# Five gather buffers instead of three in the second layer's edge loop, with three DVE scratch tiles moved into the spare part of edge_t

A Trainium2 kernel in raw Bass, reviewed for correctness before it was run.

## The reference

~~~python
import numpy as np
import jax
import jax.numpy as jnp
def _softmax(x, axis=-1):
    return jax.nn.softmax(x, axis=axis)
def _gelu(x):
    return jax.nn.gelu(x, approximate=True)
def _silu(x):
    return jax.nn.silu(x)
def _sigmoid(x):
    return jax.nn.sigmoid(x)
def _layernorm(x, axis=-1, eps=1e-05):
    m = jnp.mean(x, axis=axis, keepdims=True)
    v = jnp.var(x, axis=axis, keepdims=True)
    return (x - m) / jnp.sqrt(v + eps)
def _scatter_add(tgt, idx, src, axis=0):
    return tgt.at[idx].add(src)
def _segment_sum(src, seg, n):
    return jax.ops.segment_sum(src, seg, n)
kernel_name = 'mk_gnn_resnorm_d2_gnn_r8_bd3a6d'
def setup_inputs(seed: int=0):
    np.random.seed(seed)
    _w = jnp.asarray
    def _rec_inputs():
        import jax
        import jax.numpy as jnp
        _gk = jax.random.key(seed)
        x = -0.0005121 + 1.001 * jax.random.normal(jax.random.fold_in(_gk, 1), (12500, 32), jnp.float32)
        src = jax.random.randint(jax.random.fold_in(_gk, 2), (400000,), 0, 12500, jnp.int32)
        dst = jnp.minimum((12500 * jax.random.uniform(jax.random.fold_in(_gk, 3), (400000,)) ** 2.0).astype(jnp.int32), 99999)
        _o = jnp.argsort(dst, stable=True)
        src = src[_o]
        dst = dst[_o]
        edge_attr_2 = jax.random.uniform(jax.random.fold_in(_gk, 11), (400000, 2), jnp.float32, 0.0, 1)
        edge_attr_3 = 0.000844983 + 0.999762 * jax.random.normal(jax.random.fold_in(_gk, 12), (400000, 3), jnp.float32)
        edge_weight = jax.random.uniform(jax.random.fold_in(_gk, 14), (400000,), jnp.float32, 0.0, 1)
        return (x, src, dst, edge_attr_2, edge_attr_3, edge_weight)
    x, src, dst, edge_attr_2, edge_attr_3, edge_weight = _rec_inputs()
    def _L0_gnn_setup():
        import jax, jax.numpy as jnp
        import numpy as np
        N_NODES = 12500
        N_EDGES = 400000
        IN_CH = 32
        OUT_CH = 32
        DIM = 2
        KSIZE = 3
        def _basis(pseudo):
            p = jnp.clip(pseudo, 0.0, 1.0)
            grid = jnp.linspace(0.0, 1.0, KSIZE, dtype=p.dtype)
            dist = jnp.abs(p[:, :, None] - grid[None, None, :])
            b = jnp.maximum(1.0 - dist * (KSIZE - 1), 0.0)
            basis = jnp.einsum('ea,eb->eab', b[:, 0], b[:, 1])
            return basis.reshape(p.shape[0], -1)
        key = jax.random.key(seed)
        k1, k2, k3, k4, k5, k6 = jax.random.split(key, 6)
        x = jax.random.normal(k1, (N_NODES, IN_CH), dtype=jnp.float32)
        pseudo = jax.random.uniform(k2, (N_EDGES, DIM), dtype=jnp.float32)
        weight = jax.random.normal(k3, (KSIZE * KSIZE, IN_CH, OUT_CH), dtype=jnp.float32) / np.sqrt(IN_CH)
        root_w = jax.random.normal(k4, (OUT_CH, IN_CH), dtype=jnp.float32) / np.sqrt(IN_CH)
        root_b = jax.random.normal(k5, (OUT_CH,), dtype=jnp.float32) * 0.01
        edge_index = jax.random.randint(k6, (2, N_EDGES), 0, N_NODES, dtype=jnp.int64)
        return {'x': x, 'pseudo': pseudo, 'weight': weight, 'root_w': root_w, 'root_b': root_b, 'edge_index': edge_index}
    _L0_gnn_all = _L0_gnn_setup()
    _L0_gnn_in = {k: v for k, v in _L0_gnn_all.items() if k in ('weight', 'root_w', 'root_b')}
    del _L0_gnn_all
    def _L1_gnn_setup():
        import jax, jax.numpy as jnp
        import numpy as np
        from math import factorial, pi, sqrt
        MUL = 8
        RS = [(MUL, 0), (MUL, 1)]
        N_NODES = 2500
        N_EDGES = 80000
        FEAT_DIM = sum((m * (2 * l + 1) for m, l in RS))
        R_DIM = sum((mo * mi * (2 * min(lo, li) + 1) for mo, lo in RS for mi, li in RS))
        HIDDEN = 64
        def _cg(j1, j2, j3, m1, m2, m3):
            if m1 + m2 != m3:
                return 0.0
            f = factorial
            pre = sqrt((2 * j3 + 1) * f(j3 + j1 - j2) * f(j3 - j1 + j2) * f(j1 + j2 - j3) / f(j1 + j2 + j3 + 1))
            pre *= sqrt(f(j3 + m3) * f(j3 - m3) * f(j1 - m1) * f(j1 + m1) * f(j2 - m2) * f(j2 + m2))
            kmin = max(0, j2 - j3 - m1, j1 - j3 + m2)
            kmax = min(j1 + j2 - j3, j1 - m1, j2 + m2)
            s = 0.0
            for k in range(kmin, kmax + 1):
                s += (-1) ** k / (f(k) * f(j1 + j2 - j3 - k) * f(j1 - m1 - k) * f(j2 + m2 - k) * f(j3 - j2 + m1 + k) * f(j3 - j1 - m2 + k))
            return pre * s
        def _w3j_complex(l1, l2, l3):
            w = np.zeros((2 * l1 + 1, 2 * l2 + 1, 2 * l3 + 1))
            for m1 in range(-l1, l1 + 1):
                for m2 in range(-l2, l2 + 1):
                    m3 = -(m1 + m2)
                    if abs(m3) <= l3:
                        w[m1 + l1, m2 + l2, m3 + l3] = (-1) ** (l1 - l2 - m3) / sqrt(2 * l3 + 1) * _cg(l1, l2, l3, m1, m2, -m3)
            return w
        def _A(l):
            A = np.zeros((2 * l + 1, 2 * l + 1), dtype=complex)
            A[l, l] = 1.0
            for m in range(1, l + 1):
                A[l + m, l + m] = (-1) ** m / sqrt(2)
                A[l + m, l - m] = 1.0 / sqrt(2)
                A[l - m, l - m] = 1j / sqrt(2)
                A[l - m, l + m] = -1j * (-1) ** m / sqrt(2)
            return A
        def real_w3j(l1, l2, l3):
            wc = _w3j_complex(l1, l2, l3).astype(complex)
            wr = np.einsum('abc,ma,nb,oc->mno', wc, _A(l1).conj(), _A(l2).conj(), _A(l3).conj())
            i = int(np.argmax(np.abs(wr)))
            ph = wr.flat[i] / abs(wr.flat[i])
            wr = wr / ph
            assert np.abs(wr.imag).max() < 1e-10
            return np.real(wr).astype(np.float32)
        _W3J = {}
        for _mo, _lo in RS:
            for _mi, _li in RS:
                for _lf in range(abs(_lo - _li), _lo + _li + 1):
                    if (_lo, _lf, _li) not in _W3J:
                        _W3J[_lo, _lf, _li] = jnp.asarray(real_w3j(_lo, _lf, _li))
        _NORM = []
        for _mo, _lo in RS:
            _num = sum((mi * (2 * min(_lo, li) + 1) for mi, li in RS))
            _NORM.append(sqrt(4.0 * pi) * sqrt(2.0 * _lo + 1.0) / sqrt(_num))
        _F_OFFS = [0] + list(np.cumsum([mi * (2 * li + 1) for mi, li in RS]))
        def spherical_harmonics(rel_vec):
            r = rel_vec / jnp.linalg.norm(rel_vec, axis=-1, keepdims=True)
            x, y, z = (r[:, 0], r[:, 1], r[:, 2])
            y0 = jnp.full_like(x, 0.5 / sqrt(pi))[:, None]
            c1 = sqrt(3.0 / (4.0 * pi))
            y1 = c1 * jnp.stack([y, z, x], axis=-1)
            c2a = 0.5 * sqrt(15.0 / pi)
            c2b = 0.25 * sqrt(5.0 / pi)
            c2c = 0.25 * sqrt(15.0 / pi)
            y2 = jnp.stack([c2a * x * y, c2a * y * z, c2b * (3.0 * z * z - 1.0), c2a * x * z, c2c * (x * x - y * y)], axis=-1)
            return jnp.concatenate([y0, y1, y2], axis=-1)
        key = jax.random.key(seed)
        ks = jax.random.split(key, 6)
        features = jax.random.normal(ks[0], (N_NODES, FEAT_DIM), dtype=jnp.float32)
        abs_distances = jax.random.uniform(ks[1], (N_EDGES,), dtype=jnp.float32, minval=0.1, maxval=1.0)
        rel_vec = jax.random.normal(ks[2], (N_EDGES, 3), dtype=jnp.float32)
        edge_index = jax.random.randint(ks[3], (2, N_EDGES), 0, N_NODES, dtype=jnp.int32)
        w1 = jax.random.normal(ks[4], (1, HIDDEN), dtype=jnp.float32)
        b1 = jnp.zeros((HIDDEN,), jnp.float32)
        w2 = jax.random.normal(ks[5], (HIDDEN, R_DIM), dtype=jnp.float32) / sqrt(HIDDEN)
        b2 = jnp.zeros((R_DIM,), jnp.float32)
        return {'features': features, 'abs_distances': abs_distances, 'rel_vec': rel_vec, 'edge_index': edge_index, 'w1': w1, 'b1': b1, 'w2': w2, 'b2': b2}
    _L1_gnn_all = _L1_gnn_setup()
    _L1_gnn_in = {k: v for k, v in _L1_gnn_all.items() if k in ('w1', 'b1', 'w2', 'b2')}
    del _L1_gnn_all
    return {'x': x, 'src': src, 'dst': dst, 'edge_attr_2': edge_attr_2, 'edge_attr_3': edge_attr_3, 'edge_weight': edge_weight, 'L0_gnn_weight': _L0_gnn_in['weight'], 'L0_gnn_root_w': _L0_gnn_in['root_w'], 'L0_gnn_root_b': _L0_gnn_in['root_b'], 'L1_gnn_w1': _L1_gnn_in['w1'], 'L1_gnn_b1': _L1_gnn_in['b1'], 'L1_gnn_w2': _L1_gnn_in['w2'], 'L1_gnn_b2': _L1_gnn_in['b2']}
def reference(x, src, dst, edge_attr_2, edge_attr_3, edge_weight, L0_gnn_weight, L0_gnn_root_w, L0_gnn_root_b, L1_gnn_w1, L1_gnn_b1, L1_gnn_w2, L1_gnn_b2):
    import jax
    import jax.numpy as jnp
    def _L0_gnn_ref(x, pseudo, weight, root_w, root_b, edge_index):
        import jax, jax.numpy as jnp
        import numpy as np
        N_NODES = 12500
        N_EDGES = 400000
        IN_CH = 32
        OUT_CH = 32
        DIM = 2
        KSIZE = 3
        def _basis(pseudo):
            p = jnp.clip(pseudo, 0.0, 1.0)
            grid = jnp.linspace(0.0, 1.0, KSIZE, dtype=p.dtype)
            dist = jnp.abs(p[:, :, None] - grid[None, None, :])
            b = jnp.maximum(1.0 - dist * (KSIZE - 1), 0.0)
            basis = jnp.einsum('ea,eb->eab', b[:, 0], b[:, 1])
            return basis.reshape(p.shape[0], -1)
        row, col = (edge_index[0], edge_index[1])
        basis = _basis(pseudo)
        messages = jnp.einsum('ek,ei,kio->eo', basis, x[row], weight)
        out = jnp.zeros((x.shape[0], weight.shape[2]), dtype=x.dtype).at[col].add(messages)
        degree = jnp.zeros((x.shape[0],), dtype=x.dtype).at[col].add(jnp.ones_like(col, dtype=x.dtype))
        out = out / jnp.maximum(degree, 1.0)[:, None]
        out = out + x @ root_w.T + root_b
        return out
    def _L1_gnn_ref(features, abs_distances, rel_vec, edge_index, w1, b1, w2, b2):
        import jax, jax.numpy as jnp
        import numpy as np
        from math import factorial, pi, sqrt
        MUL = 8
        RS = [(MUL, 0), (MUL, 1)]
        N_NODES = 2500
        N_EDGES = 80000
        FEAT_DIM = sum((m * (2 * l + 1) for m, l in RS))
        R_DIM = sum((mo * mi * (2 * min(lo, li) + 1) for mo, lo in RS for mi, li in RS))
        HIDDEN = 64
        def _cg(j1, j2, j3, m1, m2, m3):
            if m1 + m2 != m3:
                return 0.0
            f = factorial
            pre = sqrt((2 * j3 + 1) * f(j3 + j1 - j2) * f(j3 - j1 + j2) * f(j1 + j2 - j3) / f(j1 + j2 + j3 + 1))
            pre *= sqrt(f(j3 + m3) * f(j3 - m3) * f(j1 - m1) * f(j1 + m1) * f(j2 - m2) * f(j2 + m2))
            kmin = max(0, j2 - j3 - m1, j1 - j3 + m2)
            kmax = min(j1 + j2 - j3, j1 - m1, j2 + m2)
            s = 0.0
            for k in range(kmin, kmax + 1):
                s += (-1) ** k / (f(k) * f(j1 + j2 - j3 - k) * f(j1 - m1 - k) * f(j2 + m2 - k) * f(j3 - j2 + m1 + k) * f(j3 - j1 - m2 + k))
            return pre * s
        def _w3j_complex(l1, l2, l3):
            w = np.zeros((2 * l1 + 1, 2 * l2 + 1, 2 * l3 + 1))
            for m1 in range(-l1, l1 + 1):
                for m2 in range(-l2, l2 + 1):
                    m3 = -(m1 + m2)
                    if abs(m3) <= l3:
                        w[m1 + l1, m2 + l2, m3 + l3] = (-1) ** (l1 - l2 - m3) / sqrt(2 * l3 + 1) * _cg(l1, l2, l3, m1, m2, -m3)
            return w
        def _A(l):
            A = np.zeros((2 * l + 1, 2 * l + 1), dtype=complex)
            A[l, l] = 1.0
            for m in range(1, l + 1):
                A[l + m, l + m] = (-1) ** m / sqrt(2)
                A[l + m, l - m] = 1.0 / sqrt(2)
                A[l - m, l - m] = 1j / sqrt(2)
                A[l - m, l + m] = -1j * (-1) ** m / sqrt(2)
            return A
        def real_w3j(l1, l2, l3):
            wc = _w3j_complex(l1, l2, l3).astype(complex)
            wr = np.einsum('abc,ma,nb,oc->mno', wc, _A(l1).conj(), _A(l2).conj(), _A(l3).conj())
            i = int(np.argmax(np.abs(wr)))
            ph = wr.flat[i] / abs(wr.flat[i])
            wr = wr / ph
            assert np.abs(wr.imag).max() < 1e-10
            return np.real(wr).astype(np.float32)
        _W3J = {}
        for _mo, _lo in RS:
            for _mi, _li in RS:
                for _lf in range(abs(_lo - _li), _lo + _li + 1):
                    if (_lo, _lf, _li) not in _W3J:
                        _W3J[_lo, _lf, _li] = jnp.asarray(real_w3j(_lo, _lf, _li))
        _NORM = []
        for _mo, _lo in RS:
            _num = sum((mi * (2 * min(_lo, li) + 1) for mi, li in RS))
            _NORM.append(sqrt(4.0 * pi) * sqrt(2.0 * _lo + 1.0) / sqrt(_num))
        _F_OFFS = [0] + list(np.cumsum([mi * (2 * li + 1) for mi, li in RS]))
        def spherical_harmonics(rel_vec):
            r = rel_vec / jnp.linalg.norm(rel_vec, axis=-1, keepdims=True)
            x, y, z = (r[:, 0], r[:, 1], r[:, 2])
            y0 = jnp.full_like(x, 0.5 / sqrt(pi))[:, None]
            c1 = sqrt(3.0 / (4.0 * pi))
            y1 = c1 * jnp.stack([y, z, x], axis=-1)
            c2a = 0.5 * sqrt(15.0 / pi)
            c2b = 0.25 * sqrt(5.0 / pi)
            c2c = 0.25 * sqrt(15.0 / pi)
            y2 = jnp.stack([c2a * x * y, c2a * y * z, c2b * (3.0 * z * z - 1.0), c2a * x * z, c2c * (x * x - y * y)], axis=-1)
            return jnp.concatenate([y0, y1, y2], axis=-1)
        src, dst = (edge_index[0], edge_index[1])
        R = jax.nn.relu(abs_distances[:, None] @ w1 + b1) @ w2 + b2
        Y = spherical_harmonics(rel_vec)
        Fj = features[src]
        E = Fj.shape[0]
        msg_blocks = []
        r_off = 0
        for i, (mo, lo) in enumerate(RS):
            acc = jnp.zeros((E, mo, 2 * lo + 1), dtype=features.dtype)
            for j, (mi, li) in enumerate(RS):
                n_lf = 2 * min(lo, li) + 1
                sz = mo * mi * n_lf
                Rb = R[:, r_off:r_off + sz].reshape(E, mo, mi, n_lf)
                r_off += sz
                Fb = Fj[:, _F_OFFS[j]:_F_OFFS[j + 1]].reshape(E, mi, 2 * li + 1)
                for k, lf in enumerate(range(abs(lo - li), lo + li + 1)):
                    C = _W3J[lo, lf, li]
                    Yf = Y[:, lf * lf:(lf + 1) * (lf + 1)]
                    acc = acc + _NORM[i] * jnp.einsum('euv,ef,evi,ofi->euo', Rb[..., k], Yf, Fb, C)
            msg_blocks.append(acc.reshape(E, -1))
        msg = jnp.concatenate(msg_blocks, axis=-1)
        out = jnp.zeros((features.shape[0], msg.shape[1]), dtype=features.dtype)
        out = out.at[dst].add(msg)
        return out
    edge_index = jnp.stack([src, dst])
    x = _layernorm(x + _L0_gnn_ref(x, edge_attr_2, L0_gnn_weight, L0_gnn_root_w, L0_gnn_root_b, edge_index), axis=-1)
    x = _layernorm(x + _L1_gnn_ref(x, edge_weight, edge_attr_3, edge_index, L1_gnn_w1, L1_gnn_b1, L1_gnn_w2, L1_gnn_b2), axis=-1)
    return x
_drawn_inputs = setup_inputs
def setup_inputs(seed=0):
    import zlib
    import numpy as np
    out = dict(_drawn_inputs(seed))
    spreads = {'L1_gnn_b1': (0.0, 0.1), 'L1_gnn_b2': (0.0, 0.1)}
    factors = {}
    for name, (base, spread) in spreads.items():
        noise = np.random.default_rng([zlib.crc32(name.encode()), seed]).standard_normal(out[name].shape)
        drawn = base * np.exp(spread * noise) if base else spread * noise
        out[name] = jnp.asarray(drawn.astype(out[name].dtype))
    for name, factor in factors.items():
        out[name] = (out[name] * factor).astype(out[name].dtype)
    return out
~~~

## The kernel before

This version passed the check below.

Parts that the change does not touch are left out, as marked.

~~~python
from contextlib import ExitStack
import concourse.bass as bass
from concourse import mybir
ALU = mybir.AluOpType
ACT = mybir.ActivationFunctionType
F32 = mybir.dt.float32
I32 = mybir.dt.int32
AX_X = mybir.AxisListType.X
P = 128
N = 12500
E = 400000
C = 32
T = E // P
G = 5
U = 5
B = T // (G * U)
TPP = 25
PL = T // TPP
WINDOW = 64
NP, NJ = 125, 100
TW = 6
HID = 64
R = 384
MUL = 8
ROW = 96
EPS = 1e-5
SLOTS = 3
CREDIT = U
SLOT = [u % SLOTS for u in range(U)]
AGO = [u - max(w for w in range(u - U, u) if SLOT[w % U] == SLOT[u]) for u in range(U)]
# ... lines 31 to 34 left out
def done(g, u):
    return g * U + (u + 1)
def freed(g, u):
    return g * U + (u - AGO[u] + 1 + CREDIT)
def filled(g, u, each):
    same = [w for w in range(U) if SLOT[w] == SLOT[u]]
    return g * (len(same) * each) + (same.index(u) + 1) * each
def build_program(nc, x, src, dst, edge_attr_2, edge_attr_3, edge_weight, weight0, root_w, root_b,
                  w1, b1, w2, b2, out):
    spans_dram = nc.dram_tensor("spans_dram", (PL, TW), F32).ap()
    table_dram = nc.dram_tensor("table_dram", (N, ROW), F32).ap()
    with ExitStack() as whole:
        def sbuf(name, shape, dtype=F32, scope=whole):
            return scope.enter_context(nc.sbuf_tensor(name, shape, dtype))
# ... lines 49 to 67 left out
def prepare_edges(nc, keep, x, src, dst, edge_attr_2, spans_dram):
# ... lines 69 to 71 left out
    with ExitStack() as ctx:
        def sbuf(name, shape, dtype=F32):
            return ctx.enter_context(nc.sbuf_tensor(name, shape, dtype))
        def sem(name):
            return ctx.enter_context(nc.semaphore(name))
# ... lines 77 to 85 left out
        turn = [ctx.enter_context(nc.psum_tensor(f"turn{n}", [P, 4, P], F32)) for n in range(4)]
# ... lines 87 to 103 left out
        @block.gpsimd
        def _(pool):
            pool.memset(ident[:, :], 0.0).then_inc(ident_made, 1)
            pool.wait_ge(ident_made, 1)
            pool.affine_select(out=ident[:, :], in_=ident[:, :], compare_op=ALU.not_equal, fill=1.0, base=0,
                               pattern=[[-1, P]], channel_multiplier=1).then_inc(ident_made, 1)
            pool.iota(keep["iota"][:, :], [[1, WINDOW]], base=0, channel_multiplier=0,
                      allow_small_or_imprecise_dtypes=True).then_inc(iota_made, 1)
        @block.scalar
# ... lines 113 to 116 left out
        def _(pe):
            pe.wait_ge(ident_made, 2)
            for n, (what, k0, width) in enumerate(groups):
                if what == "src":
                    pe.wait_ge(src_cast, 1)
# ... lines 122 to 125 left out
                if n >= 4:
                    pe.wait_ge(turn_used, n - 3)
                for k in range(width):
                    t = k0 + k
                    block_in = {"src": src_f[:, t * P:(t + 1) * P], "dst": dst_f[:, t * P:(t + 1) * P],
# ... lines 131 to 134 left out
        def _(dve):
# ... lines 136 to 151 left out
            target = {"src": src_t[:, :], "dst": rel_t[:, :], "p0": pos[:, 0, :], "p1": pos[:, 1, :]}
            for n, (what, k0, width) in enumerate(groups):
                dve.wait_ge(turned, n + 1)
                to = target[what].rearrange("e (p k) -> e k p", k=TPP)[:, k0:k0 + width, :]
                dve.tensor_copy(to, turn[n % 4][:, 0:width, 0:PL]).then_inc(turn_used, 1)
            dve.wait_ge(turn_used, len(groups))
            link(dve.tensor_scalar(pos[:, :, :], pos[:, :, :], 0.0, 1.0, ALU.max, ALU.min))
            link(dve.tensor_scalar(pos[:, :, :], pos[:, :, :], 2.0, -1.0, ALU.mult, ALU.add))
            factors = edge_t[:, :].rearrange("e (t c) -> e t c", c=6)
            for c in range(2):
                dve.tensor_scalar(factors[:, :, 3 * c], pos[:, c, :], -1.0, 0.0, ALU.mult, ALU.max)
                link(dve.tensor_scalar(factors[:, :, 3 * c + 2], pos[:, c, :], 0.0, None, ALU.max))
                link(dve.tensor_tensor(factors[:, :, 3 * c + 1], factors[:, :, 3 * c], factors[:, :, 3 * c + 2], ALU.add))
                link(dve.tensor_scalar(factors[:, :, 3 * c + 1], factors[:, :, 3 * c + 1], -1.0, 1.0, ALU.mult, ALU.add))
# ... lines 166 to 168 left out
                rel = rel_t[:, :].rearrange("e (b m t) -> e b m t", m=U, t=G)[:, :, m, :]
                dve.tensor_tensor(rel, rel, first[:, :, m:m + 1].to_broadcast([P, B, G]), ALU.subtract)
            link(dve.tensor_reduce(widest[:, :], first[0:1, :, U], AX_X, ALU.max))
            link(dve.tensor_copy(keep["span_i"][:, :], widest[:, :]))
def load_passes(eng, keep):
    return eng.value_load(keep["span_i"][0:1, 0:1], min_val=0, max_val=N - 1) // WINDOW + 1
def start_passes(dve, keep, step, steps):
    dve.tensor_scalar(keep["window"][:, :], keep["iota"][:, :], -float(WINDOW), None, ALU.add)
    dve.tensor_scalar(keep["base_now"][:, :], keep["base_f"][0:1, :], -float(WINDOW), None, ALU.add).then_inc(step, 1)
    dve.wait_ge(step, steps + 1)
    return steps + 1
def next_pass(dve, keep, step, before):
    dve.tensor_scalar(keep["window"][:, :], keep["window"][:, :], float(WINDOW), None, ALU.add)
    dve.tensor_scalar(keep["base_now"][:, :], keep["base_now"][:, :], float(WINDOW), None, ALU.add).then_inc(step, 1)
    dve.wait_ge(step, before + 1)
    dve.tensor_scalar(keep["base_i"][:, :].rearrange("o (b u) -> o b u", u=U),
                      keep["base_now"][:, :].rearrange("o (b w) -> o b w", w=TW)[:, :, 0:U], float(N), None, ALU.min).then_inc(step, 1)
    dve.wait_ge(step, before + 2)
def load_offsets(nc, keep, first, n=U):
    row = keep["base_i"][0:1, bass.ds(first, n)]
    _, values = nc.values_load_multi_w_load_instructions(row, engines=(mybir.EngineType.DVE,), min_val=0, max_val=N,
                                                         skip_runtime_bounds_check_because="first destinations are node numbers, and clamped to N")
    return values
def pool_gathers(nc, pool, keep, table, idx, rows, width, idx_ready, gathers_begun, rows_used, rows_landed):
    src_t = keep["src_t"]
    passes = load_passes(pool, keep)
    def gather(g, i, u):
        pool.wait_ge(rows_used, freed(g, u))
        if u in (0, 3):
            n = 3 if u == 0 else 2
            pool.tensor_copy(idx[u // 3][:, 0:n * G], src_t[:, bass.ds(i * (U * G) + u * G, n * G)]).then_inc(idx_ready, 1)
            pool.wait_ge(idx_ready, g * 2 + (1 + u // 3))
        pool.sem_inc(gathers_begun, 1)
        for j in range(G):
            column = (u % 3) * G + j
            pool.indirect_dma_start(out=rows[SLOT[u]][:, j, 0:width], out_offset=None, in_=table,
                                    in_offset=bass.IndirectOffsetOnAxis(ap=idx[u // 3][:, column:column + 1], axis=0)
                                    ).then_inc(rows_landed[SLOT[u]], 16)
    with pool.Fori(0, passes) as p:
        with pool.Fori(0, B) as i:
            g = p * B + i
            for u in range(U):
                gather(g, i, u)
def spline_edges(nc, keep, x, weight0):
    acc, edge_t, rel_t = keep["acc"], keep["edge_t"], keep["rel_t"]
    K = 9 * C
    CH = K // 3
    with ExitStack() as ctx:
        def sbuf(name, shape, dtype=F32):
            return ctx.enter_context(nc.sbuf_tensor(name, shape, dtype))
        def ring(name, shape, dtype=F32):
            return [sbuf(f"{name}{n}", shape, dtype) for n in range(SLOTS)]
        def sem(name):
            return ctx.enter_context(nc.semaphore(name))
        idx = [sbuf("idx_a", [P, 3 * G], I32), sbuf("idx_b", [P, 2 * G], I32)]
        rows = ring("rows", [P, G, C])
        basis = ring("basis", [P, G, 9])
        spread = ring("spread", [P, G, K + 1])
        hot = ring("hot", [P, G, WINDOW])
        sums = ring("sums", [CH + 1, 3 * WINDOW])
        wk = sbuf("wk", [CH + 1, 3, C + 1])
        sums_ps = [ctx.enter_context(nc.psum_tensor(f"sums_ps{n}", [P, 512], F32)) for n in range(SLOTS)]
        msg_ps = [ctx.enter_context(nc.psum_tensor(f"msg_ps{n}", [P, 512], F32)) for n in range(SLOTS)]
        gathers_begun = sem("l0_gathers_begun")
        step, wk_landed, wk_ready, idx_ready = sem("l0_step"), sem("wk_landed"), sem("wk_ready"), sem("l0_idx_ready")
        rows_landed = [sem(f"l0_rows_landed{n}") for n in range(SLOTS)]
        basis_ready, spread_ready, hot_ready = sem("basis_ready"), sem("spread_ready"), sem("l0_hot_ready")
        summed, sums_ready, msg_ready, added = sem("summed"), sem("sums_ready"), sem("l0_msg_ready"), sem("l0_added")
# ... lines 237 to 242 left out
        @block.gpsimd
        def _(pool):
            pool_gathers(nc, pool, keep, x, idx, rows, C, idx_ready, gathers_begun, spread_ready, rows_landed)
        @block.vector
        def _(dve):
            dve.memset(wk[:, :, :], 0.0).then_inc(wk_ready, 1)
            for n in range(SLOTS):
                dve.memset(spread[n][:, :, K:K + 1], 1.0)
            dve.memset(acc[:, :], 0.0)
            dve.wait_ge(wk_ready, 1)
            dve.memset(wk[CH:CH + 1, 2, C:C + 1], 1.0).then_inc(wk_ready, 1)
            dve.sem_inc(spread_ready, CREDIT)
            steps = start_passes(dve, keep, step, 0)
            passes = load_passes(dve, keep)
            factors = edge_t[:, :].rearrange("e (t c) -> e t c", c=6)
            def build(g, i, u):
                s = SLOT[u]
                tiles = bass.ds(i * (U * G) + u * G, G)
                f = factors[:, tiles, :]
                dve.wait_ge(summed, freed(g, u))
                dve.tensor_tensor(basis[s][:, :, :].rearrange("e t (a b) -> e t a b", b=3),
                                  f[:, :, 0:3].unsqueeze(3).to_broadcast([P, G, 3, 3]),
                                  f[:, :, 3:6].unsqueeze(2).to_broadcast([P, G, 3, 3]), ALU.mult).then_inc(basis_ready, 1)
                dve.tensor_tensor(hot[s][:, :, :], keep["window"][:, :].unsqueeze(1).to_broadcast([P, G, WINDOW]),
                                  rel_t[:, tiles].unsqueeze(2).to_broadcast([P, G, WINDOW]), ALU.is_equal).then_inc(hot_ready, 1)
                dve.wait_ge(basis_ready, done(g, u))
                dve.wait_ge(rows_landed[s], filled(g, u, 16 * G))
                dve.tensor_tensor(spread[s][:, :, 0:K].rearrange("e t (k c) -> e t k c", c=C),
                                  basis[s][:, :, :].unsqueeze(3).to_broadcast([P, G, 9, C]),
                                  rows[s][:, :, :].unsqueeze(2).to_broadcast([P, G, 9, C]), ALU.mult).then_inc(spread_ready, 1)
            def add(g, u, offset):
                dve.wait_ge(msg_ready, done(g, u) + CREDIT)
                dve.wait_ge(added, g * U + (u + CREDIT))
                at = acc[0:C + 1, bass.ds(offset, WINDOW)]
                dve.tensor_tensor(at, at, msg_ps[SLOT[u]][0:C + 1, 0:WINDOW], ALU.add).then_inc(added, 1)
            dve.sem_inc(summed, CREDIT)
            dve.sem_inc(msg_ready, CREDIT)
            dve.sem_inc(added, CREDIT)
            LAG = 2
            with dve.Fori(0, passes) as p:
# ... lines 283 to 298 left out
        def _(pe):
# ... lines 300 to 302 left out
            def sum_edges(g, u):
                s = SLOT[u]
                pe.wait_ge(hot_ready, done(g, u))
                pe.wait_ge(spread_ready, done(g, u) + CREDIT)
                pe.wait_ge(sums_ready, freed(g, u))
                for j in range(G):
                    for c in (2, 0, 1):
# ... lines 310 to 314 left out
            def weigh(g, u):
                s = SLOT[u]
                pe.wait_ge(sums_ready, done(g, u) + CREDIT)
                pe.wait_ge(added, freed(g, u))
                for c in range(3):
                    m = CH + (c == 2)
# ... lines 321 to 337 left out
        def _(act):
            act.sem_inc(sums_ready, CREDIT)
            passes = load_passes(act, keep)
            with act.Fori(0, passes) as p:
                with act.Fori(0, B) as i:
                    g = p * B + i
                    for u in range(U):
                        s = SLOT[u]
                        act.wait_ge(summed, done(g, u) + CREDIT)
                        act.wait_ge(msg_ready, freed(g, u))
                        act.activation(sums[s][0:CH, 0:2 * WINDOW], sums_ps[s][0:CH, 0:2 * WINDOW], ACT.Copy)
                        act.activation(sums[s][0:CH + 1, 2 * WINDOW:3 * WINDOW], sums_ps[s][0:CH + 1, 2 * WINDOW:3 * WINDOW],
# ... lines 350 to 357 left out
def normalise(dve, nodes, mean, square, var, tail, link, root):
# ... lines 359 to 361 left out
    link(dve.tensor_reduce(mean, t, AX_X, ALU.add))
    link(dve.tensor_scalar(mean, mean, 1.0 / C, None, ALU.mult))
    link(dve.tensor_tensor(t, t, mean.unsqueeze(2).to_broadcast(spread), ALU.subtract))
    link(dve.tensor_tensor(sq, t, t, ALU.mult))
# ... lines 366 to 369 left out
def spline_nodes(nc, keep, root_w, root_b, edge_attr_3, table_dram):
    acc, nodes, ident, edge_t = keep["acc"], keep["nodes"], keep["ident"], keep["edge_t"]
    Q = 4
    groups = NJ // Q
    with ExitStack() as ctx:
        def sbuf(name, shape, dtype=F32):
            return ctx.enter_context(nc.sbuf_tensor(name, shape, dtype))
        def psum(name):
            return ctx.enter_context(nc.psum_tensor(name, [P, 512], F32))
        def sem(name):
            return ctx.enter_context(nc.semaphore(name))
# ... lines 381 to 398 left out
        attr = acc[0:PL, 0:3 * TPP * P]
        table = edge_t[0:NP, 0:NJ * ROW]
        length = edge_t[:, 5 * T:6 * T]
        turns = [(c, k, min(4, TPP - k)) for c in range(3) for k in range(0, TPP, 4)]
        @block.sync
        def _(sp):
# ... lines 405 to 410 left out
            sp.wait_ge(table_ready, 1)
            sp.dma_start(table_dram.rearrange("(p j) w -> p (j w)", p=NP), table).then_inc(table_stored, 16)
            sp.wait_ge(table_stored, 16)
        @block.tensor
        def _(pe):
# ... lines 416 to 436 left out
            pe.wait_ge(rel_landed, 16)
            for n, (c, k0, width) in enumerate(turns):
                if n >= 2:
                    pe.wait_ge(rel_used, n - 1)
                for k in range(width):
                    t = k0 + k
                    last = pe.transpose(turn_ps[n % 2][:, k * P:k * P + PL], attr[:, 3 * t * P + c:3 * (t + 1) * P:3], ident[0:PL, 0:PL])
# ... lines 444 to 457 left out
        def _(dve):
# ... lines 459 to 465 left out
            for n in range(groups):
# ... lines 467 to 470 left out
                dve.tensor_tensor(part, part, root_ps[b][0:NP, 0:Q * C], ALU.add)
                link(dve.tensor_scalar(count[:, b, :], agg[:, :, C], 1.0, None, ALU.max))
                link(dve.reciprocal(count[:, b, :], count[:, b, :]))
                dve.tensor_tensor(mean_e[:, b, :, :], agg[:, :, 0:C], count[:, b, :].unsqueeze(2).to_broadcast([NP, Q, C]),
# ... lines 475 to 482 left out
            normalise(dve, nodes[0:NP, :], mean[:, :], edge_t[0:NP, 0:NJ * C], var[:, :], rootv[:, :], link, root)
            link(dve.memset(table, 0.0))
            rows = table.rearrange("p (j k w) -> p j k w", k=6, w=16)
            t = nodes[0:NP, :].rearrange("p (j c) -> p j c", c=C)
            dve.tensor_copy(rows[:, :, 0, 0:MUL], t[:, :, 0:MUL])
            for k in range(1, 6):
                o = (k - 1) % 3
                last = dve.tensor_copy(rows[:, :, k, 0:MUL], t[:, :, MUL + o:MUL + 3 * MUL:3])
            last.then_inc(table_ready, 1)
            dve.wait_ge(table_stored, 16)
            rho = edge_t[:, 0:3 * T].rearrange("e (t c) -> e t c", c=3)
            for n, (c, k0, width) in enumerate(turns):
                dve.wait_ge(rel_turned, n + 1)
                to = rho[:, :, (c + 2) % 3].rearrange("e (p k) -> e k p", k=TPP)[:, k0:k0 + width, :]
                src_ps = turn_ps[n % 2][:, 0:width * P].rearrange("e (k p) -> e k p", p=P)[:, :, 0:PL]
                dve.tensor_copy(to, src_ps).then_inc(rel_used, 1)
            dve.wait_ge(rel_used, len(turns))
            square = acc[:, 0:3 * T].rearrange("e (t c) -> e t c", c=3)
            link(dve.tensor_tensor(square, rho[:, :, 0:3], rho[:, :, 0:3], ALU.mult))
            link(dve.tensor_reduce(length, square, AX_X, ALU.add))
            inverse_root(dve, length, link, root, acc[:, 0:T], acc[:, T:2 * T])
            link(dve.tensor_tensor(rho[:, :, 0:3], rho[:, :, 0:3], length.unsqueeze(2).to_broadcast([P, T, 3]), ALU.mult))
def tensor_edges(nc, keep, table_dram, edge_weight, w1, b1, w2, b2):
    acc, edge_t, rel_t, ident = keep["acc"], keep["edge_t"], keep["rel_t"], keep["ident"]
    c00, c01, c10 = 0.25, 0.25, (3.0 / 32.0) ** 0.5
    k0, k1, k2 = (1.0 / 32.0) ** 0.5, 3.0 ** 0.5 / 8.0, 0.375
    RA = 16 * 16
    OUTS = 16 + 3 * MUL
    I17 = 17
    PR = OUTS * I17
    HALF = 16 * I17
    X, Y = 3, G - 3
    with ExitStack() as ctx:
        def sbuf(name, shape, dtype=F32):
            return ctx.enter_context(nc.sbuf_tensor(name, shape, dtype))
        def ring(name, shape, dtype=F32):
            return [sbuf(f"{name}{n}", shape, dtype) for n in range(SLOTS)]
        def psum(name, shape):
            return ctx.enter_context(nc.psum_tensor(name, shape, F32))
        def sem(name):
            return ctx.enter_context(nc.semaphore(name))
        idx = [sbuf("idx1_a", [P, 3 * G], I32), sbuf("idx1_b", [P, 2 * G], I32)]
        rows = ring("rows1", [P, G, ROW])
        dist = ring("dist", [HID, G * P])
        hidden = ring("hidden", [P, G * P])
        hot = ring("hot1", [P, G, WINDOW])
        rho5 = ring("rho5", [P, G, 5])
        red = ring("red", [P, 2 * 16])
        dots = sbuf("dots", [P, G, 3, MUL])
        turn_a = sbuf("turn_a", [P, G, 3, MUL])
        turn_b = sbuf("turn_b", [P, G, 3, MUL])
        along = sbuf("along", [P, G, MUL])
        spare = edge_t[:, 3 * T:6 * T]
        spots = [spare[:, n * G * PR:(n + 1) * G * PR] for n in range(2)]
        past = 2 * G * PR
        parts = [[spots[0][:, 0:X * PR], spots[0][:, X * PR:G * PR]], [spots[1][:, 0:X * PR], spots[1][:, X * PR:G * PR]],
                 [sbuf("prods_2x", [P, X * PR])[:, :], spare[:, past:past + Y * PR]]]
        past += Y * PR
        prods = [[half.rearrange("e (t o i) -> e t o i", o=OUTS, i=I17) for half in slot] for slot in parts]
        w2p = spare[:, past:past + R]
        w2raw = spare[0:HID + 1, past + R:past + 2 * R]
        w1c, b1c = sbuf("w1c", [HID, 1]), sbuf("b1c", [HID, 1])
        radial = [psum("radial_x", [P, X, 512]), psum("radial_y", [P, Y, 512])]
        sums_ps = [psum(f"sums1_ps{n}", [P, 512]) for n in range(SLOTS)]
        TURN = 320
        gathers_begun = sem("l1_gathers_begun")
        step, idx_ready, w_landed, w_zero, w_ready = sem("l1_step"), sem("l1_idx_ready"), sem("w_landed"), sem("w_zero"), sem("w_ready")
        rows_landed = [sem(f"l1_rows_landed{n}") for n in range(SLOTS)]
        dist_landed = [sem(f"dist_landed{n}") for n in range(SLOTS)]
        hidden_ready, hot_ready, rho_ready = sem("hidden_ready"), sem("l1_hot_ready"), sem("rho_ready")
        dots_ready, turns_ready, inputs_ready = sem("dots_ready"), sem("turns_ready"), sem("inputs_ready")
        radial_ready = [sem("radial_x_ready"), sem("radial_y_ready")]
        prods_ready = [sem("prods_x_ready"), sem("prods_y_ready")]
        along_ready, full_ready, summed, red_ready = sem("along_ready"), sem("full_ready"), sem("l1_summed"), sem("red_ready")
        turned, added = sem("l1_turned"), sem("l1_added")
        block = ctx.enter_context(nc.Block())
        @block.sync
        def _(sp):
            sp.dma_start(w2raw[0:HID, :], w2).then_inc(w_landed, 16)
            sp.dma_start(w2raw[HID:HID + 1, :], b2.rearrange("(o r) -> o r", o=1)).then_inc(w_landed, 16)
            sp.dma_start(w1c[:, :], w1.rearrange("o h -> h o")).then_inc(w_landed, 16)
            sp.dma_start(b1c[:, :], b1.rearrange("(h o) -> h o", o=1)).then_inc(w_landed, 16)
            passes = load_passes(sp, keep)
            with sp.Fori(0, passes) as p:
                with sp.Fori(0, B) as i:
                    g = p * B + i
                    for u in range(U):
                        sp.wait_ge(hidden_ready, freed(g, u))
                        part = edge_weight[bass.ds(i * (U * G * P) + u * G * P, G * P)]
                        sp.dma_start(dist[SLOT[u]][:, :], part.rearrange("(o e) -> o e", o=1).to_broadcast([HID, G * P])
                                     ).then_inc(dist_landed[SLOT[u]], 16)
        @block.gpsimd
        def _(pool):
            pool_gathers(nc, pool, keep, table_dram, idx, rows, ROW, idx_ready, gathers_begun, prods_ready[1], rows_landed)
        @block.scalar
        def _(act):
            act.wait_ge(w_landed, 64)
            act.sem_inc(hidden_ready, CREDIT)
            rho_t = edge_t[:, 0:3 * T].rearrange("e (t c) -> e t c", c=3)
            passes = load_passes(act, keep)
            with act.Fori(0, passes) as p:
                with act.Fori(0, B) as i:
                    g = p * B + i
                    for u in range(U):
                        s = SLOT[u]
                        tiles = bass.ds(i * (U * G) + u * G, G)
                        act.wait_ge(full_ready, freed(g, u))
                        act.activation(rho5[s][:, :, 0:3], rho_t[:, tiles, :], ACT.Copy)
                        act.activation(rho5[s][:, :, 3:5], rho_t[:, tiles, 0:2], ACT.Copy).then_inc(rho_ready, 1)
                        act.wait_ge(dist_landed[s], filled(g, u, 16))
                        act.wait_ge(radial_ready[1], freed(g, u))
                        act.activation(hidden[s][0:HID, :], dist[s][:, :], ACT.Relu, bias=b1c[:, 0:1], scale=w1c[:, 0:1]
                                       ).then_inc(hidden_ready, 1)
        @block.tensor
        def _(pe):
            pe.wait_ge(w_ready, 1)
            pe.sem_inc(radial_ready[1], CREDIT)
            passes = load_passes(pe, keep)
            def radials(g, u):
                s = SLOT[u]
                pe.wait_ge(hidden_ready, done(g, u) + CREDIT)
                for h, (j0, tiles) in enumerate(((0, X), (X, Y))):
                    pe.wait_ge(prods_ready[h], g * U + (u + CREDIT))
                    for j in range(tiles):
                        last = pe.matmul(radial[h][:, j, 0:R], hidden[s][:, (j0 + j) * P:(j0 + j + 1) * P], w2p[:, :],
                                         start=True, stop=True)
                    last.then_inc(radial_ready[h], 1)
            def sum_edges(g, u):
                s = SLOT[u]
                pe.wait_ge(full_ready, done(g, u) + CREDIT)
                pe.wait_ge(hot_ready, done(g, u))
                pe.wait_ge(added, freed(g, u))
                for j in range(G):
                    h, t = (0, j) if j < X else (1, j - X)
                    for k in range(2):
                        last = pe.matmul(sums_ps[s][k * WINDOW:(k + 1) * WINDOW, 0:HALF], hot[s][:, j, :],
                                         prods[s][h][:, t, MUL + 16 * k:MUL + 16 * (k + 1), :].rearrange("e o i -> e (o i)"),
                                         start=(j == 0), stop=(j == G - 1))
                last.then_inc(summed, 1)
            def turn(g, u):
                s = SLOT[u]
                pe.wait_ge(red_ready, done(g, u))
                for k in range(2):
# ... lines 626 to 647 left out
        def _(dve):
            for n in range(SLOTS):
                dve.memset(hidden[n][HID:P, :], 0.0).then_inc(w_zero, 1)
            dve.memset(w2p[:, :], 0.0).then_inc(w_zero, 1)
            dve.memset(acc[:, :], 0.0)
            dve.wait_ge(w_zero, SLOTS + 1)
            for n in range(SLOTS):
                dve.memset(hidden[n][HID:HID + 1, :], 1.0)
                dve.memset(red[n][:, :], 0.0)
                for h in range(2):
                    dve.memset(prods[n][h][:, :, MUL:2 * MUL, 16:I17], 0.0)
            dve.wait_ge(w_landed, 64)
            K = HID + 1
            mul2 = lambda lo: w2raw[:, lo:lo + 64].rearrange("h (u v) -> h u v", v=MUL)
            r11 = w2raw[:, 192:R].rearrange("h (u v k) -> h u v k", v=MUL, k=3)
            pa = w2p[0:K, 0:RA].rearrange("h (o i) -> h o i", i=16)
            pb = w2p[0:K, RA:R].rearrange("h (o i) -> h o i", i=16)
            dve.tensor_scalar(pa[:, MUL:16, 0:MUL], mul2(0), c00, None, ALU.mult)
            dve.tensor_scalar(pa[:, MUL:16, MUL:16], mul2(64), c01, None, ALU.mult)
            dve.tensor_scalar(pa[:, 0:MUL, 0:MUL], mul2(128), c10, None, ALU.mult)
            dve.tensor_scalar(pa[:, 0:MUL, MUL:16], r11[:, :, :, 2], k2, None, ALU.mult)
            dve.tensor_scalar(pb[:, :, MUL:16], r11[:, :, :, 1], k1, None, ALU.mult)
            dve.tensor_scalar(pb[:, :, 0:MUL], r11[:, :, :, 2], -k2 / 3.0, None, ALU.mult).then_inc(w_zero, 1)
            dve.wait_ge(w_zero, SLOTS + 2)
            dve.scalar_tensor_tensor(out=pb[:, :, 0:MUL], in0=r11[:, :, :, 0], scalar=k0, in1=pb[:, :, 0:MUL], op0=ALU.mult,
                                     op1=ALU.add).then_inc(w_ready, 1)
            dve.sem_inc(added, CREDIT)
            for h in range(2):
                dve.sem_inc(prods_ready[h], CREDIT)
            dve.sem_inc(full_ready, CREDIT)
            dve.sem_inc(summed, CREDIT)
            steps = start_passes(dve, keep, step, 0)
            passes = load_passes(dve, keep)
            VEC = [P, G, 3, MUL]
            def inputs_a(g, i, u):
                s = SLOT[u]
                tiles = bass.ds(i * (U * G) + u * G, G)
                comp = rows[s][:, :, :].rearrange("e t (k w) -> e t k w", w=16)
                dve.wait_ge(rho_ready, done(g, u))
                dve.wait_ge(rows_landed[s], filled(g, u, 16 * G))
                dve.tensor_tensor(dots[:, :, :, :], comp[:, :, 1:4, 0:MUL], rho5[s][:, :, 0:3].unsqueeze(3).to_broadcast(VEC), ALU.mult
                                  ).then_inc(dots_ready, 1)
                dve.tensor_tensor(turn_a[:, :, :, :], comp[:, :, 3:6, 0:MUL], rho5[s][:, :, 1:4].unsqueeze(3).to_broadcast(VEC), ALU.mult)
                dve.tensor_tensor(turn_b[:, :, :, :], comp[:, :, 2:5, 0:MUL], rho5[s][:, :, 2:5].unsqueeze(3).to_broadcast(VEC), ALU.mult
                                  ).then_inc(turns_ready, 1)
                dve.wait_ge(summed, freed(g, u))
                dve.tensor_tensor(hot[s][:, :, :], keep["window"][:, :].unsqueeze(1).to_broadcast([P, G, WINDOW]),
                                  rel_t[:, tiles].unsqueeze(2).to_broadcast([P, G, WINDOW]), ALU.is_equal).then_inc(hot_ready, 1)
            def inputs_b(g, u):
                s = SLOT[u]
                comp = rows[s][:, :, :].rearrange("e t (k w) -> e t k w", w=16)
                dve.wait_ge(dots_ready, done(g, u))
                dve.tensor_reduce(comp[:, :, 0, MUL:16], dots[:, :, :, :].rearrange("e t o v -> e t v o"), AX_X, ALU.add)
                dve.wait_ge(turns_ready, done(g, u))
                dve.tensor_tensor(comp[:, :, 1:4, MUL:16], turn_a[:, :, :, :], turn_b[:, :, :, :], ALU.subtract).then_inc(inputs_ready, 1)
            def products(g, u, h):
                s = SLOT[u]
                j0, tiles = ((0, X), (X, Y))[h]
                if h == 0:
                    dve.wait_ge(inputs_ready, done(g, u))
                    dve.wait_ge(summed, freed(g, u))
                dve.wait_ge(radial_ready[h], done(g, u) + (CREDIT if h else 0))
                comp = rows[s][:, j0:j0 + tiles, :].rearrange("e t (k w) -> e t k w", w=16)
                ra = radial[h][:, :, 0:RA].rearrange("e t (o i) -> e t o i", i=16)
                dve.tensor_tensor(prods[s][h][:, :, 0:16, 0:16], ra, comp[:, :, 0:1, :].to_broadcast([P, tiles, 16, 16]), ALU.mult)
                for j in range(tiles):
                    rb = radial[h][:, j, RA:R].rearrange("e (u i) -> e u i", i=16).unsqueeze(2).to_broadcast([P, MUL, 3, 16])
                    last = dve.tensor_tensor(prods[s][h][:, j, 16:OUTS, 0:16].rearrange("e (u o) i -> e u o i", o=3), rb,
                                             comp[:, j, 1:4, :].unsqueeze(1).to_broadcast([P, MUL, 3, 16]), ALU.mult)
                last.then_inc(prods_ready[h], 1)
            def reduce_along(g, u, h):
                j0, tiles = ((0, X), (X, Y))[h]
                dve.wait_ge(prods_ready[h], done(g, u) + CREDIT)
                dve.tensor_reduce(along[:, j0:j0 + tiles, :], prods[SLOT[u]][h][:, :, 0:MUL, 0:16], AX_X, ALU.add).then_inc(along_ready, 1)
            def spread_along(g, u):
                s = SLOT[u]
                dve.wait_ge(along_ready, g * (2 * U) + 2 * (u + 1))
                for h, (j0, tiles) in enumerate(((0, X), (X, Y))):
                    VEC3 = [P, tiles, MUL, 3]
                    last = dve.tensor_tensor(prods[s][h][:, :, 16:OUTS, 16].rearrange("e t (u o) -> e t u o", o=3),
                                             along[:, j0:j0 + tiles, :].unsqueeze(3).to_broadcast(VEC3),
                                             rho5[s][:, j0:j0 + tiles, 0:3].unsqueeze(2).to_broadcast(VEC3), ALU.mult)
                last.then_inc(full_ready, 1)
            def reduce_sums(g, u):
                s = SLOT[u]
                dve.wait_ge(summed, done(g, u) + CREDIT)
                dve.tensor_reduce(red[s][:, 0:16], sums_ps[s][:, 0:HALF].rearrange("w (o i) -> w o i", i=I17), AX_X, ALU.add
                                  ).then_inc(red_ready, 1)
            def add(g, u, offset):
                dve.wait_ge(turned, done(g, u))
                dve.wait_ge(added, g * U + (u + CREDIT))
                at = acc[0:48, bass.ds(offset, WINDOW)]
                dve.tensor_tensor(at, at, sums_ps[SLOT[u]][0:48, TURN:TURN + WINDOW], ALU.add).then_inc(added, 1)
            with dve.Fori(0, passes) as p:
                next_pass(dve, keep, step, p * 2 + steps)
                inputs_a(p * B, 0, 0)
                inputs_b(p * B, 0)
                def body(i, first, last):
                    g = p * B + i
                    behind = (None, None) + tuple(load_offsets(nc, keep, 0, U - 2)) if first else load_offsets(nc, keep, i * U - 2)
                    for u in range(U):
                        if not last or u + 1 < U:
                            gn, un = place(g, u + 1)
                            i_n = place(i, u + 1)[0]
                            ahead = True
                        else:
                            ahead = False
                        products(g, u, 0)
# ... lines 756 to 776 left out
def tensor_nodes(nc, keep, out):
    acc, nodes, ident, edge_t = keep["acc"], keep["nodes"], keep["ident"], keep["edge_t"]
    Q = 10
    groups = NJ // Q
    with ExitStack() as ctx:
        def sem(name):
            return ctx.enter_context(nc.semaphore(name))
        agg_ps = [ctx.enter_context(nc.psum_tensor(f"agg1_ps{n}", [P, 512], F32)) for n in range(2)]
        mean = ctx.enter_context(nc.sbuf_tensor("mean1", [NP, NJ], F32))
        var = ctx.enter_context(nc.sbuf_tensor("var1", [NP, NJ], F32))
        rootv = ctx.enter_context(nc.sbuf_tensor("rootv1", [NP, NJ], F32))
# ... lines 788 to 826 left out
_INS = ["x", "src", "dst", "edge_attr_2", "edge_attr_3", "edge_weight", "L0_gnn_weight", "L0_gnn_root_w", "L0_gnn_root_b",
        "L1_gnn_w1", "L1_gnn_b1", "L1_gnn_w2", "L1_gnn_b2"]
def kernel(**inputs):
# ... lines 830 to 835 left out
    for name in _INS:
        a = _np.ascontiguousarray(inputs[name])
        arrays[f"in_{name}"] = a
        args.append(nc.dram_tensor(f"in_{name}", a.shape, _mybir.dt.from_np(a.dtype), kind="ExternalInput").ap())
    result = nc.dram_tensor("out", (N, C), _mybir.dt.float32, kind="ExternalOutput").ap()
# ... lines 841 to 844 left out
~~~

## The change

The second layer's gathers get one row buffer and one landing semaphore per sub-step `u`, so the Pool queue can run up to five sub-steps ahead of the vector engine instead of two or three. `pool_gathers` recognises the deeper ring by `len(rows) == U` and then waits for the use of the same buffer one trip earlier; the first layer keeps its three-slot ring. To pay for the larger rows, `dots`, `turn_a` and `turn_b` move from their own SBUF tensors into the unused tail of `edge_t`.

~~~diff
--- before.py
+++ after.py
@@ -189,22 +189,23 @@
     _, values = nc.values_load_multi_w_load_instructions(row, engines=(mybir.EngineType.DVE,), min_val=0, max_val=N,
                                                          skip_runtime_bounds_check_because="first destinations are node numbers, and clamped to N")
     return values
 def pool_gathers(nc, pool, keep, table, idx, rows, width, idx_ready, gathers_begun, rows_used, rows_landed):
+    own = len(rows) == U
     src_t = keep["src_t"]
     passes = load_passes(pool, keep)
     def gather(g, i, u):
-        pool.wait_ge(rows_used, freed(g, u))
+        pool.wait_ge(rows_used, g * U + (u - U + 1 + CREDIT) if own else freed(g, u))
         if u in (0, 3):
             n = 3 if u == 0 else 2
             pool.tensor_copy(idx[u // 3][:, 0:n * G], src_t[:, bass.ds(i * (U * G) + u * G, n * G)]).then_inc(idx_ready, 1)
             pool.wait_ge(idx_ready, g * 2 + (1 + u // 3))
         pool.sem_inc(gathers_begun, 1)
         for j in range(G):
             column = (u % 3) * G + j
-            pool.indirect_dma_start(out=rows[SLOT[u]][:, j, 0:width], out_offset=None, in_=table,
+            pool.indirect_dma_start(out=rows[u if own else SLOT[u]][:, j, 0:width], out_offset=None, in_=table,
                                     in_offset=bass.IndirectOffsetOnAxis(ap=idx[u // 3][:, column:column + 1], axis=0)
-                                    ).then_inc(rows_landed[SLOT[u]], 16)
+                                    ).then_inc(rows_landed[u if own else SLOT[u]], 16)
     with pool.Fori(0, passes) as p:
         with pool.Fori(0, B) as i:
             g = p * B + i
             for u in range(U):
@@ -521,17 +522,14 @@
             return ctx.enter_context(nc.psum_tensor(name, shape, F32))
         def sem(name):
             return ctx.enter_context(nc.semaphore(name))
         idx = [sbuf("idx1_a", [P, 3 * G], I32), sbuf("idx1_b", [P, 2 * G], I32)]
-        rows = ring("rows1", [P, G, ROW])
+        rows = [sbuf(f"rows1_{n}", [P, G, ROW]) for n in range(U)]
         dist = ring("dist", [HID, G * P])
         hidden = ring("hidden", [P, G * P])
         hot = ring("hot1", [P, G, WINDOW])
         rho5 = ring("rho5", [P, G, 5])
         red = ring("red", [P, 2 * 16])
-        dots = sbuf("dots", [P, G, 3, MUL])
-        turn_a = sbuf("turn_a", [P, G, 3, MUL])
-        turn_b = sbuf("turn_b", [P, G, 3, MUL])
         along = sbuf("along", [P, G, MUL])
         spare = edge_t[:, 3 * T:6 * T]
         spots = [spare[:, n * G * PR:(n + 1) * G * PR] for n in range(2)]
         past = 2 * G * PR
@@ -540,15 +538,17 @@
         past += Y * PR
         prods = [[half.rearrange("e (t o i) -> e t o i", o=OUTS, i=I17) for half in slot] for slot in parts]
         w2p = spare[:, past:past + R]
         w2raw = spare[0:HID + 1, past + R:past + 2 * R]
+        past += 2 * R
+        dots, turn_a, turn_b = [spare[:, past + n * 120:past + (n + 1) * 120].rearrange("e (t o v) -> e t o v", o=3, v=MUL) for n in range(3)]
         w1c, b1c = sbuf("w1c", [HID, 1]), sbuf("b1c", [HID, 1])
         radial = [psum("radial_x", [P, X, 512]), psum("radial_y", [P, Y, 512])]
         sums_ps = [psum(f"sums1_ps{n}", [P, 512]) for n in range(SLOTS)]
         TURN = 320
         gathers_begun = sem("l1_gathers_begun")
         step, idx_ready, w_landed, w_zero, w_ready = sem("l1_step"), sem("l1_idx_ready"), sem("w_landed"), sem("w_zero"), sem("w_ready")
-        rows_landed = [sem(f"l1_rows_landed{n}") for n in range(SLOTS)]
+        rows_landed = [sem(f"l1_rows_landed{n}") for n in range(U)]
         dist_landed = [sem(f"dist_landed{n}") for n in range(SLOTS)]
         hidden_ready, hot_ready, rho_ready = sem("hidden_ready"), sem("l1_hot_ready"), sem("rho_ready")
         dots_ready, turns_ready, inputs_ready = sem("dots_ready"), sem("turns_ready"), sem("inputs_ready")
         radial_ready = [sem("radial_x_ready"), sem("radial_y_ready")]
@@ -681,11 +681,11 @@
             VEC = [P, G, 3, MUL]
             def inputs_a(g, i, u):
                 s = SLOT[u]
                 tiles = bass.ds(i * (U * G) + u * G, G)
-                comp = rows[s][:, :, :].rearrange("e t (k w) -> e t k w", w=16)
+                comp = rows[u][:, :, :].rearrange("e t (k w) -> e t k w", w=16)
                 dve.wait_ge(rho_ready, done(g, u))
-                dve.wait_ge(rows_landed[s], filled(g, u, 16 * G))
+                dve.wait_ge(rows_landed[u], (g + 1) * (16 * G))
                 dve.tensor_tensor(dots[:, :, :, :], comp[:, :, 1:4, 0:MUL], rho5[s][:, :, 0:3].unsqueeze(3).to_broadcast(VEC), ALU.mult
                                   ).then_inc(dots_ready, 1)
                 dve.tensor_tensor(turn_a[:, :, :, :], comp[:, :, 3:6, 0:MUL], rho5[s][:, :, 1:4].unsqueeze(3).to_broadcast(VEC), ALU.mult)
                 dve.tensor_tensor(turn_b[:, :, :, :], comp[:, :, 2:5, 0:MUL], rho5[s][:, :, 2:5].unsqueeze(3).to_broadcast(VEC), ALU.mult
@@ -694,9 +694,9 @@
                 dve.tensor_tensor(hot[s][:, :, :], keep["window"][:, :].unsqueeze(1).to_broadcast([P, G, WINDOW]),
                                   rel_t[:, tiles].unsqueeze(2).to_broadcast([P, G, WINDOW]), ALU.is_equal).then_inc(hot_ready, 1)
             def inputs_b(g, u):
                 s = SLOT[u]
-                comp = rows[s][:, :, :].rearrange("e t (k w) -> e t k w", w=16)
+                comp = rows[u][:, :, :].rearrange("e t (k w) -> e t k w", w=16)
                 dve.wait_ge(dots_ready, done(g, u))
                 dve.tensor_reduce(comp[:, :, 0, MUL:16], dots[:, :, :, :].rearrange("e t o v -> e t v o"), AX_X, ALU.add)
                 dve.wait_ge(turns_ready, done(g, u))
                 dve.tensor_tensor(comp[:, :, 1:4, MUL:16], turn_a[:, :, :, :], turn_b[:, :, :, :], ALU.subtract).then_inc(inputs_ready, 1)
@@ -706,9 +706,9 @@
                 if h == 0:
                     dve.wait_ge(inputs_ready, done(g, u))
                     dve.wait_ge(summed, freed(g, u))
                 dve.wait_ge(radial_ready[h], done(g, u) + (CREDIT if h else 0))
-                comp = rows[s][:, j0:j0 + tiles, :].rearrange("e t (k w) -> e t k w", w=16)
+                comp = rows[u][:, j0:j0 + tiles, :].rearrange("e t (k w) -> e t k w", w=16)
                 ra = radial[h][:, :, 0:RA].rearrange("e t (o i) -> e t o i", i=16)
                 dve.tensor_tensor(prods[s][h][:, :, 0:16, 0:16], ra, comp[:, :, 0:1, :].to_broadcast([P, tiles, 16, 16]), ALU.mult)
                 for j in range(tiles):
                     rb = radial[h][:, j, RA:R].rearrange("e (u i) -> e u i", i=16).unsqueeze(2).to_broadcast([P, MUL, 3, 16])
~~~

## The check

The check is the build for the chip, then a run in the instruction-level simulator with its race detector on. The run must end, and the outputs must be finite and agree with the reference within bounds. The ways it can end:

A. it passes
B. a data race: two accesses to the same memory (SBUF, PSUM or DRAM) that nothing orders, a PSUM bank conflict among them
C. a semaphore race: a wait that different increments can meet, or an increment or clear that is not ordered with a wait and can change what the wait sees
D. deadlock or hang: instructions wait on each other for ever, whether the build finds the cycle, the simulator stops, or the run times out
E. NaN or inf turns up in an output or on the way
F. wrong values: finite, but they differ from the reference by more than the check allows
G. a read of memory that was never written or still holds another tile's data, or an access out of bounds
H. the build refuses the kernel: no space, an operand or instruction that the hardware rules do not allow, or a check of the builder such as low-precision accumulation
I. the chip stops the program with an error

## The review, before the run

**Row buffers.** Let n = g·U + u. Buffer `rows[u]` was last used by step n−5. The new wait is `g * U + (u - U + 1 + CREDIT)` = n+1. `prods_ready[1]` starts at the credit of 5 and gains one per finished `products(.., 1)`, so n+1 means that step n−5 is finished. Nothing reads rows after `products`, since `reduce_along` and `spread_along` use `prods` and `rho5`. The first five waits, 1 to 5, are met by the credit. Safe.

**Landing semaphores.** Each trip puts five DMAs of 16 on `rows_landed[u]`, which is 80, and `(g + 1) * (16 * G)` waits for 80(g+1). The next trip's DMAs on that semaphore are issued only after `products(g, u, 1)`, which follows the wait. No foreign increment can meet it. Safe.

**First layer.** `rows` has length 3 there, so `own` is false and both the slots and `freed` are unchanged.

**Scratch in `spare`.** `spare` has 9375 columns. The two spots take 6800, the Y part 1360 (8160), and `w2p` and `w2raw` 768 (8928). Three tiles of 120 end at 9288. There is no overlap with `prods`, the weights or `rho_t` in columns 0 to 3T. The shape 5·3·8 = 120 matches. Only DVE touches these tiles, and its waits on `dots_ready` and `turns_ready` are unchanged.

**Space.** Rows grow by 3840 bytes per partition and the moved tiles give back 1440, so the net is +2400. An estimate of the long-lived tensors (about 173.5 KB) plus this scope (about 37.9 KB) gives about 211.4 KB against about 212,800 bytes. It is tight, and the hidden allocations are not counted exactly.

**Deadlock and initialisation.** The Pool wait only becomes weaker, so no cycle is added. Every gather writes all 96 columns before use, and the scratch tiles are written before they are read.

**Index tiles: the place that deserves the least trust.** `idx` is still two tiles. `idx[0]` feeds the gathers of u = 0, 1, 2 and `idx[1]` those of u = 3, 4. Pool overwrites them with `pool.tensor_copy(idx[u // 3][:, 0:n * G], ...)` at u = 0 and u = 3. The only wait before that copy is the one on `rows_used`; nothing waits for the gathers that read the old indices.

With three slots this wait covered them indirectly. AGO is [2, 2, 5, 3, 3]. At (g+1, 0) Pool waited for products of (g, 3). DVE reaches those only after it has seen the rows of (g, 0), (g, 1) and (g, 2) land, so every reader of `idx[0]` was complete. At (g, 3) it waited for (g, 0), which covers (g−1, 4), the last reader of `idx[1]`. The three-and-two split fits these distances exactly.

With five buffers, Pool at (g+1, 0) waits only for products of (g, 0). `inputs_a` runs at most one step ahead, so DVE may have seen (g, 1) land, but nothing shows (g, 2) landed. Its five gathers read columns 10 to 14 of `idx[0]`, and the copy rewrites columns 0 to 14. First case: at n = 5 the wait is for 6, met after step 0's products, while step 2's gathers may be in flight.

Same-queue order does not close this. The Trainium skill's DMA page says that the completion semaphore is the ordering an author has, and its GPSIMD page says that consecutive Pool instructions are no barrier between the cores. `idx_ready` only orders a copy before the gathers that follow it. `gathers_begun` is raised before the gathers, so it says nothing about their end.

The doubt left is whether the checker treats the index read as part of the DMA or as finished at issue on Pool. The care taken in the old split suggests the former.

Chances: A 21%, B 65%, C 2%, D 1%, E 1%, F 3%, G 1%, H 6%, I 0%.

Forecast: B

## The result

The version failed with a data race.

~~~text
RaceCondition: Single-core race (core 0)
WRITE(idx1_a) without proper synchronization with prior op READ(idx1_a) that updates l1_rows_landed2 to 16, but this WRITE only waited on l1_rows_landed2 >= 0.
Prior Instruction I-2277 :  PL DMACopy out=[dt.float32@rows1_2_set:[[480, 128], [1, 96]]] in=[dt.float32@table_dram_set:[[96, 12500], [1, 96]], dt.int32@idx1_a_set+10:[[15, 128], [1, 1]], R[Pool_last_index_2275]] queue=qPoolDynamic mode=Copy oob_is_err=True cce_op=AluOpType.bypass single_packet=False ant_dge_precooked=False  update:S[l1_rows_landed2]+=16
Current Instruction I-2224 :  PL TensorCopy out=[dt.int32@idx1_a_set:[[15, 128], [1, 15]]] in=[dt.int32@src_t_set:R[Pool_tmp_2229][[3125, 128], [1, 15]]]  update:S[l1_idx_ready]++1
~~~

## The repair

A later version passed the same check. Against the failing version:

~~~diff
--- before.py
+++ after.py
@@ -188,19 +188,20 @@
     row = keep["base_i"][0:1, bass.ds(first, n)]
     _, values = nc.values_load_multi_w_load_instructions(row, engines=(mybir.EngineType.DVE,), min_val=0, max_val=N,
                                                          skip_runtime_bounds_check_because="first destinations are node numbers, and clamped to N")
     return values
 def pool_gathers(nc, pool, keep, table, idx, rows, width, idx_ready, gathers_begun, rows_used, rows_landed):
     own = len(rows) == U
     src_t = keep["src_t"]
     passes = load_passes(pool, keep)
     def gather(g, i, u):
-        pool.wait_ge(rows_used, g * U + (u - U + 1 + CREDIT) if own else freed(g, u))
+        ago = {0: 3, 3: 4}.get(u, U) if own else AGO[u]
+        pool.wait_ge(rows_used, g * U + (u - ago + 1 + CREDIT))
         if u in (0, 3):
             n = 3 if u == 0 else 2
             pool.tensor_copy(idx[u // 3][:, 0:n * G], src_t[:, bass.ds(i * (U * G) + u * G, n * G)]).then_inc(idx_ready, 1)
             pool.wait_ge(idx_ready, g * 2 + (1 + u // 3))
         pool.sem_inc(gathers_begun, 1)
         for j in range(G):
             column = (u % 3) * G + j
             pool.indirect_dma_start(out=rows[u if own else SLOT[u]][:, j, 0:width], out_offset=None, in_=table,
                                     in_offset=bass.IndirectOffsetOnAxis(ap=idx[u // 3][:, column:column + 1], axis=0)
~~~

## Why

**The fault.** The change gives each sub-step its own row buffer and replaces the Pool wait by `pool.wait_ge(rows_used, g * U + (u - U + 1 + CREDIT) if own else freed(g, u))`. That wait is right for the row buffers. The wait it replaces was also what protected the index tiles, and those were not deepened: `idx` still has two tiles, rewritten by `pool.tensor_copy(idx[u // 3][:, 0:n * G], ...)` at u = 0 and u = 3. `idx[0]` is read by the gathers of u = 0, 1 and 2, and `idx[1]` by those of u = 3 and 4.

**The arithmetic.** Let n = g·U + u. `prods_ready[1]` starts at 5 and gains one for each finished step. A wait for n + 6 − ago therefore shows that step n − ago has finished.

- Before the change, ago at u = 0 was `AGO[0]` = 2. Step n−2 is u = 3 of the trip before. DVE can finish its products only after it has seen the rows of u = 0, 1 and 2 land, so every reader of `idx[0]` was done.
- After the change, ago is 5. Step n−5 is u = 0 of the trip before, which says nothing about u = 2.

**The message.** The prior read is at `idx1_a_set+10`. Column 10 is `(u % 3) * G + j` with u = 2 and j = 0. It updates `l1_rows_landed2` to 16, the first of five increments of 16 on that semaphore, so it belongs to the first trip.

The write covers 15 columns, which makes it the u = 0 copy. Pool issues the first trip's copy before that read, so the write is a later one. The earliest is at n = 5, where Pool waits only for `prods_ready[1]` ≥ 6, that is, for step 0. Nothing Pool has waited on implies any landing on `l1_rows_landed2`, and the tool reports `>= 0`.

**The repair.** `ago = {0: 3, 3: 4}.get(u, U) if own else AGO[u]` makes the wait depend on the last reader of the index tile at the two sub-steps that rewrite one.

- At u = 0, n−3 is u = 2 of the trip before. Its products come after DVE's wait on `rows_landed[2]`, and DVE has passed the waits for u = 0 and 1 as well.
- At u = 3, n−4 is u = 4 of the trip before, the last reader of `idx[1]`.

Both waits also imply that step n−5 has finished, so the row buffers stay protected. For u = 1, 2 and 4, ago is 5 and the wait is the failing version's. For the first layer, `AGO[u]` gives exactly the value of `freed(g, u)`.

This is a cure and not a silencing: the copy now follows the completion of the gathers that read the old indices. The price is less run-ahead at u = 0 and u = 3. The repaired version ran to its end without deadlock; Pool waits only for steps whose gathers it has already issued.

The move of `dots`, `turn_a` and `turn_b` into `spare` is untouched by the repair, and the repaired version passes with it.

**Not settled.** The message shows only the `idx[0]` hazard at u = 2. Whether the u = 3 entry was needed depends on where DVE's look-ahead call of `inputs_a` stands relative to `products(.., 1)`, in lines left out. A repair with only the u = 0 entry was not run.

## On a chip

It may do harm: a gather that took its row numbers from `idx[0]` after the overwrite would fetch the next trip's source rows and give finite wrong sums. The Trainium skill's page "DMA: Bandwidth & Descriptors" gives the completion semaphore as the ordering an author has, and its "GPSIMD Engine Reference" says consecutive Pool instructions are no barrier between the Q7 cores. Neither says when a gather has finished reading its index column, and no chip run is shown, so how likely the harm is remains open.

## The review in hindsight

The review named the cause and the letter. The deciding step was to go on after the row-buffer wait had proved correct and ask what else that wait had been guarding: "With three slots this wait covered them indirectly." Comparing step n−2 with step n−5 at u = 0 then gave the columns (10 to 14 of `idx[0]`), the sub-step (u = 2) and the earliest trip (n = 5, wait for 6), all of which fit the tool's message.

Its stated doubt, whether the index read counts as part of the DMA, was settled by the message, which ties the read of `idx1_a` to the update of `l1_rows_landed2`.

One small gap: in the new version it worked out only the copy at u = 0. The copy at u = 3 now waits for u = 3 of the trip before, while u = 4 also reads `idx[1]`. The same arithmetic would have flagged it for a check against the look-ahead order, and the repair lengthens that wait too.

## What to carry to other kernels

When a ring is deepened and its wait relaxed, list every buffer that the old wait protected, not only the one that was deepened. For each buffer left at its old depth, find every reader before the next write and work out in step numbers whether the new wait still implies the completion of each. An indirect DMA reads its index tile as well as its table: in the failing run the checker counted that read as still open because nothing Pool had waited on implied the DMA's completion, and it accepted the repaired version, where Pool's wait implies it through DVE.
